# A change to a kernel

A Trainium2 kernel in raw Bass. Each change is traced through the code before it is run; then its result is given, and at the end why.

## The inputs

From the reference program:

~~~python
kernel_name = 'mk_gnn_preln_d2_gnn_r8_5fbe4b'
~~~

The reference program's inputs, by name, type and shape:

~~~text
x: float32 [1250, 512]
src: int32 [40000]
dst: int32 [40000]
edge_attr_512: float32 [40000, 512]
L0_gnn_Wm: float32 [512, 512]
L0_gnn_bm: float32 [512]
L0_gnn_Wu: float32 [512, 1024]
L0_gnn_bu: float32 [512]
L0_gnn_gamma: float32 [512]
L0_gnn_beta: float32 [512]
L1_gnn_W1: float32 [512, 1024]
L1_gnn_b1: float32 [1024]
L1_gnn_W2: float32 [1024, 512]
L1_gnn_b2: float32 [512]
L1_gnn_eps: float32 [1]
~~~

## The kernel

This version passes the check below. Parts that the changes do not touch are left out, as marked.

~~~python
from contextlib import ExitStack
import concourse.bass as bass
from concourse import mybir
F32 = mybir.dt.float32
F32R = mybir.dt.float32r
BF16 = mybir.dt.bfloat16
I32 = mybir.dt.int32
U16 = mybir.dt.uint16
ALU = mybir.AluOpType
ACT = mybir.ActivationFunctionType
AX = mybir.AxisListType
P = 128
SUB = 4
SLOTS = 4
HOTS = 3
SUM_HOTS = 3
TURNS = 2
W = 22
# ... lines 19 to 27 stand in the diff
    HID = W1.shape[1]
    NT = -(-N // P)
    NP = NT * P
    TAIL = N - (NT - 1) * P
    FC = D // P
    KC = HID // P
    GE = SUB * P
    NG = -(-E // GE)
    ETAIL = E - (NG - 1) * GE
    GP = NG + 1
    HB = NT
    KW = HB * W
    AW = NP + W
    SWD = NP + QUAD
    QS = [(0, 512), (512, 512), (1024, 256)]
    NQ = len(QS)
# ... lines 44 to 49 stand in the diff
    H0_AT = list(range(2, 2 + NT))
# ... lines 51 to 62 stand in the diff
    PIECE_AT = FULL + 2
    DEG_AT = PIECE_AT + 6
# ... lines 65 to 68 left out
    assert IN_LOOP <= 2 * NT and HAS_AT + NT <= NG and DEG_AT < OUT_AT
    DEG_BANK = 2
    CHUNK_BANK = [0, 1, 4, 5]
    at = [-(-nc.sbuf_base // 64) * 64]
    def place(name, shape, dt, offset=None):
# ... lines 74 to 79 left out
        return nc.alloc_sbuf_tensor_at(name, shape, dt, offset=offset), offset
    X, x_at = place("X", [P, NT, D], F32)
# ... lines 82 to 84 left out
    A16, a16_at = place("A16", [P, HB, AW], U16)
    aggT, agg_at = place("aggT", [P, FC, SWD], F32)
# ... lines 87 to 90 left out
    WuN, _ = place("WuN", [P, FC, 2 * D], F32, agg_at)
# ... lines 92 to 113 left out
    dst_f, valid, big, hi_f, srel, lo_f, key, tmpf = [place("g_" + name, [P, GE], F32, arc_at + n * GE * 4)[0] for n, name in enumerate(g_names)]
    dst_i, _ = place("dst_i", [P, GE], I32, arc_at + 8 * GE * 4)
    src_i, _ = place("src_i", [P, GE], I32, arc_at + 9 * GE * 4)
# ... lines 117 to 123 left out
    idxT = {n: place("T_" + n, [P, SUB, GP], F32)[0] for n in ("srel", "lo", "hi", "dE")}
# ... lines 125 to 135 left out
    iotaF, _ = place("iotaF", [P, P], F32)
    iotaP, _ = place("iotaP", [P, 256, 2], BF16)
    ident, _ = place("ident", [P, P], F32)
    gammaB, _ = place("gammaB", [P, D], F32)
    buB, bu_at = place("buB", [P, D], F32)
# ... lines 141 to 146 left out
    bmC, _ = place("bmC", [P, FC], F32)
    b1C, _ = place("b1C", [P, KC], F32)
    epsC, epsC_at = place("epsC", [P, 1], F32)
    eps1, _ = place("eps1", [P, 1], F32)
    warm, _ = place("warm", [P, 1], F32, epsC_at)
    m4, _ = place("m4", [P, 4], F32)
    offs, _ = place("offs", [P, 4], U16)
    offrow, _ = place("offrow", [1, NG * 4], U16)
# ... lines 155 to 172 left out
    assert at[0] <= nc.sbuf_usable_end, at[0] - nc.sbuf_usable_end
    ctx = ExitStack()
    with ctx:
        ps = ctx.enter_context(nc.psum_tensor("ps", [P, 8, 512], F32))
        def sem(name):
            return ctx.enter_context(nc.semaphore(name))
# ... lines 179 to 185 stand in the diff
        consts = sem("consts")
        conv = sem("conv")
        counts_done = sem("counts_done")
        deg_mm = sem("deg_mm")
        counts_zero = sem("counts_zero")
        ct_done = sem("ct_done")
# ... lines 192 to 199 left out
        g_ready = sem("g_ready")
        gen_add = sem("gen_add")
# ... lines 202 to 208 stand in the diff
        h1T_mm = sem("h1T_mm")
        h1_ready = sem("h1_ready")
# ... lines 211 to 219 left out
        lo_ready = sem("lo_ready")
        hotK_ready = sem("hotK_ready")
# ... lines 222 to 228 stand in the diff
        low0_ready = sem("low0_ready")
        most_ready = sem("most_ready")
        nb2_ready = sem("nb2_ready")
        nb_ready = sem("nb_ready")
        o_aggr = sem("o_aggr")
# ... lines 234 to 240 stand in the diff
        piece_ready = sem("piece_ready")
        prep = sem("prep")
# ... lines 243 to 248 left out
        small_in = sem("small_in")
# ... lines 250 to 253 left out
        sums_zero = sem("sums_zero")
# ... lines 255 to 263 left out
        ve_ready = sem("ve_ready")
        w1_in = sem("w1_in")
        w2_in = sem("w2_in")
        wm_in = sem("wm_in")
        wu1_in = sem("wu1_in")
        wu2_in = sem("wu2_in")
        wuT_done = sem("wuT_done")
        wuT_mm = sem("wuT_mm")
        x1_aggr = sem("x1_aggr")
        x1_ready = sem("x1_ready")
        x1_stats = sem("x1_stats")
        x_in = sem("x_in")
# ... lines 276 to 278 left out
        ea_in = [sem(f"ea_in{s}") for s in range(SLOTS)]
        xt_in = [sem(f"xt_in{i}") for i in range(TB)]
        block = ctx.enter_context(nc.Block())
        edge_g = edge[0:(NG - 1) * GE, :].rearrange("(g h p j) d -> g p h j d", h=2, p=P, j=2)
        edge_tail = edge[(NG - 1) * GE:E, :].rearrange("(p j) d -> p j d", j=2)
        TP = ETAIL // 2
        GEN = NG * (1 + HB)
        @block.sync
        def _(sp):
            sp.wait_ge(pads_set, 2)
            for t, a in ((dst_i, dst), (src_i, src)):
                sp.dma_start(t[0:NG - 1, :], a[0:(NG - 1) * GE].rearrange("(g e) -> g e", e=GE)).then_inc(idx_in, 16)
# ... lines 291 to 304 stand in the diff
                if n < NG - 1:
# ... lines 306 to 316 stand in the diff
                                sp.dma_start(genE[:].rearrange("p (h j) d -> p h j d", h=2),
                                             edge_g[bass.ds(g, 1)].rearrange("g p h j d -> (g p) h j d")).then_inc(gen_ea_in, 16)
# ... lines 319 to 322 left out
            sp.dma_start(betaB[:], beta.rearrange("(a d) -> a d", a=1).broadcast_to([P, D])).then_inc(late_in, 16)
            sp.wait_ge(deg_step, 3 + NT)
            sp.dma_start(b2B[:], b2.rearrange("(a d) -> a d", a=1).broadcast_to([P, D])).then_inc(late_in, 16)
# ... lines 326 to 339 left out
            for b in range(NT):
                rows = P if b < NT - 1 else TAIL
                sp.wait_ge(y_done, b + 1)
                sp.dma_start(out[b * P:b * P + rows, :], U[0:rows, b, :]).then_inc(stored, 16)
            sp.wait_ge(stored, 16 * NT)
        @block.gpsimd
# ... lines 346 to 369 stand in the diff
                pool.wait_ge(hi0_ready, b + 1)
                pool.wait_ge(hT_mm, b + 1)
                nc.gpsimd.tensor_tensor(Hl[:, b, :], X[:, b, :], Hh[:, b, :].bitcast(F32), ALU.subtract).then_inc(low0_ready, 1)
            def add_sums_of(n):
                _, loaded = nc.values_load_multi_w_load_instructions(
                    offrow[0:1, n * 4:n * 4 + 2].bitcast(I32), engines=(mybir.EngineType.Pool,), min_val=0, max_val=(NP << 16) - 1,
                    skip_runtime_bounds_check_because="a pair of least indices of nodes")
                for half, first in enumerate((loaded[0] & 0xFFFF, loaded[0] >> 16)):
                    first = nc.s_assert_within(first, 0, NP - 1, skip_runtime_bounds_check_because="each is the least of indices of nodes")
                    cols = aggT[:, :, bass.ds(first, W)]
                    if half == 0:
                        pool.wait_ge(turned_out, n + 1)
                    if n > 0 or half > 0:
                        pool.wait_ge(early_step, n * 2 + half)
                    sums = turned_sums[n % TURNS][:].rearrange("p (f q) -> p f q", f=FC)[:, :, half * QUAD:half * QUAD + W]
                    nc.gpsimd.tensor_tensor(cols, sums, cols, ALU.add).then_inc(early_step, 1)
            pool.wait_ge(offs_in, 16)
            pool.wait_ge(sums_zero, 1)
# ... lines 388 to 406 left out
            with pool.Fori(0, NT) as b:
                t = U[:, bass.ds(b, 1), :]
                nc.gpsimd.tensor_tensor(t, t, b2B[:].rearrange("p (a d) -> p a d", a=1), ALU.add).then_inc(res_step, 1)
                pool.wait_ge(res_step, b * 3 + 1)
                nc.gpsimd.tensor_tensor(t, t, Hh[:, bass.ds(b, 1), :].bitcast(F32), ALU.add).then_inc(res_step, 1)
                pool.wait_ge(res_step, b * 3 + 2)
# ... lines 413 to 419 stand in the diff
                nc.scalar.copy(Wu1T[:, k, :] if k < FC else Wu2T[:, k - FC, :], ps[:, 6 + n % 2, :]).then_inc(wuT_done, 1)
# ... lines 421 to 432 stand in the diff
                    act.wait_ge(turned, n - TURNS + 1)
                nc.scalar.copy(packed_sums[n % TURNS][:], ps[:, n % 2, 0:D // 2]).then_inc(packed_out, 1)
            def turned_copy(n):
# ... lines 436 to 438 left out
                nc.scalar.copy(turned_sums[n % TURNS][:], ps[:, 2 + n % 2, 0:D // 2]).then_inc(turned_out, 1)
            def h0(b):
                if b == 0:
                    act.wait_ge(nb_ready, 1)
                nc.scalar.activation(X[:, b, :], X[:, b, :], ACT.Relu, bias=nb0[:, b:b + 1], scale=rs0[:, b:b + 1]).then_inc(h0_ready, 1)
            def transposed_h0(b):
                act.wait_ge(hT_mm, b + 1)
                nc.scalar.copy(U[:, b, :], ps[:, ASIDE_BANK["transpose", b], :]).then_inc(hT_done, 1)
# ... lines 447 to 455 stand in the diff
                    act.wait_ge(add_step, 2 * NG)
                if q == 1:
                    act.wait_ge(piece_mm, c + 1)
                if q == 2:
                    act.wait_ge(piece_mm, 2 * NT)
# ... lines 461 to 469 stand in the diff
                if 0 < n <= EARLY:
                    turned_copy(n - 1)
                if n - 1 in ASIDE:
# ... lines 473 to 480 stand in the diff
                    if H0_AT[b] == n:
                        h0(b)
                    if HH_AT[b] == n:
# ... lines 484 to 490 stand in the diff
            for i in range(NG - CONV_AT, len(PIECES)):
                piece_conv(i)
# ... lines 493 to 496 left out
            with act.If(large > COUNT_MAX):
                for c in range(NT):
                    ins = nc.scalar.copy(AR[:, c, :], A16[:, c, 0:NP])
                ins.then_inc(extra_conv, 1)
                act.wait_ge(extra_add, NQ)
            def full_conv(c):
                nc.scalar.copy(AR[:, c, :], A16[:, c, 0:NP]).then_inc(conv, 1)
            def h0_again(b):
# ... lines 505 to 507 left out
                nc.scalar.activation(h0t[b % TB][:], xt[b % TB][:], ACT.Relu, bias=nb0[:, b:b + 1], scale=rs0[:, b:b + 1]).then_inc(h0t_ready, 1)
# ... lines 509 to 511 left out
            def h1(b):
                act.wait_ge(nb2_ready, b + 1)
                act.wait_ge(piece_mm, 2 * NT + b + 1)
                nc.scalar.activation(X[:, b, :], U[:, b, :], ACT.Relu, bias=nb[:, b:b + 1], scale=rs2[:, b:b + 1]).then_inc(h1_ready, 1)
            def h1_high(b):
                act.wait_ge(h1_ready, b + 1)
                nc.scalar.copy(Hh[:, b, :], X[:, b, :]).then_inc(hi1_ready, 1)
            def h1T(b):
                act.wait_ge(h1T_mm, b + 1)
                act.wait_ge(c_mm, b + 1)
                nc.scalar.activation(aggT[:, :, b * P:(b + 1) * P], ps[:, 6 + b % 2, :].rearrange("p (f n) -> p f n", f=FC),
                                     ACT.Copy, scale=eps1[:, 0:1]).then_inc(h1T_done, 1)
# ... lines 524 to 536 left out
            def hidden(start, cols, n):
                for k in range(KC):
                    act.wait_ge(hid_mm, n * KC + k + 1)
                    nc.scalar.activation(hid[:, k, bass.ds(start, cols)], ps[:, CHUNK_BANK[k % 4], 0:cols], ACT.Relu,
                                         bias=b1C[:, k:k + 1]).then_inc(hid_done, 1)
# ... lines 542 to 545 left out
        def _(dve):
            V = nc.vector
            count = [0]
            def step(ins):
                count[0] += 1
                ins.then_inc(prep, 1)
                dve.wait_ge(prep, count[0])
            V.memset(ps[:, 0:2, 0:256], 0.0).then_inc(banks_zero, 1)
            dve.wait_ge(consts, 2)
            V.tensor_scalar(ident[:], iotaF[:], pid[:, 0:1], None, ALU.is_equal).then_inc(ident_ready, 1)
            dve.wait_ge(idx_in, 64)
            G = slice(0, NG)
            def halves(t):
# ... lines 559 to 588 stand in the diff
                n1 = idxT["srel"][:, :, n:n + 1].broadcast_to([P, SUB, W])
                V.tensor_tensor(oneD[n % SUM_HOTS][:], iotaF[:, 0:W].rearrange("p (a n) -> p a n", a=1).broadcast_to([P, SUB, W]), n1,
                                ALU.is_equal).then_inc(hotD_ready, 1)
            def pair_hots(p, hot, width, name, ready):
                if p >= HOTS:
                    dve.wait_ge(counts_done, 2 * (p - HOTS + 1))
                groups = min(2, NG - 2 * p)
                halves_of = 2 * groups
                iota = iotaP[:, 0:width].rearrange("p (a c) j -> p a c j", a=1).broadcast_to([P, halves_of, width, 2])
                mine = pairT[name][:, 2 * p:2 * p + groups].rearrange("p g h (a j) -> p (g h) a j", a=1).broadcast_to([P, halves_of, width, 2])
                V.tensor_tensor(hot[p % HOTS][:, 0:groups].rearrange("p g h c j -> p (g h) c j"), iota, mine, ALU.is_equal).then_inc(ready, 1)
            def key_hots(p):
                pair_hots(p, oneK, KW, "key", hotK_ready)
            def source_hots(p):
                pair_hots(p, oneS, P, "lo", hotS_ready)
# ... lines 604 to 609 left out
            def add_counts(m, half, first):
                cols = A16[:, :, bass.ds(first, W)]
                if half == 0:
                    dve.wait_ge(counts_done, m + 1)
                if m > 0 or half > 0:
                    dve.wait_ge(add_step, m * 2 + half)
                V.tensor_tensor(cols, ps[:, 4 + m % 2, half * KW:(half + 1) * KW].rearrange("p (h w) -> p h w", w=W), cols, ALU.add).then_inc(add_step, 1)
            def turn_blocks(n):
# ... lines 618 to 622 left out
                V.transpose(turned_sums[n % TURNS][:], ps[:, n % 2, 0:D // 2]).then_inc(blocks_turned, 1)
            def add_sums_of(n, half, first):
                cols = aggT[:, :, bass.ds(first, W)]
                if half == 0:
                    dve.wait_ge(blocks_turned, n + 1 - EARLY)
                if n == EARLY and half == 0:
                    dve.wait_ge(early_step, 2 * EARLY)
                else:
                    dve.wait_ge(sum_step, (n - EARLY) * 2 + half)
                sums = turned_sums[n % TURNS][:].rearrange("p (h k w) -> p h k w", h=2, w=QUAD)[:, half, :, 0:W]
                V.tensor_tensor(cols, sums, cols, ALU.add).then_inc(sum_step, 1)
            def bias_out():
# ... lines 635 to 640 stand in the diff
                if c > 1:
                    dve.wait_ge(fold_step, c - 1)
                here = A16[:, c, 0:NP]
# ... lines 644 to 646 left out
                before = A16[:, 0, 0:NP] if c == 1 else acc[:]
                V.tensor_tensor(Dsum[:] if c == HB - 1 else acc[:], before, here, ALU.add).then_inc(fold_step, 1)
            def degrees():
                dve.wait_ge(deg_mm, 1)
                V.tensor_reduce(most1_f[0:1, 0:1], ps[0:1, DEG_BANK, 256:256 + P], AX.X, ALU.max).then_inc(most_ready, 1)
# ... lines 652 to 657 left out
            def has_bias(b):
# ... lines 659 to 662 left out
                V.scalar_tensor_tensor(U[:, b, :], cbB[:], has[:, b:b + 1], U[:, b, :], ALU.mult, ALU.add).then_inc(deg_step, 1)
            def piece_out(q, f):
# ... lines 665 to 675 stand in the diff
            for b in range(NT):
                V.bn_stats(stats[:, b, :], X[:, b, :]).then_inc(ln0, 1)
# ... lines 678 to 681 left out
            V.tensor_scalar(ve[:], mv[:, :, 1], EPS, None, ALU.add).then_inc(ve_ready, 1)
            dve.wait_ge(offs_in, 16)
# ... lines 684 to 691 stand in the diff
                    turn_blocks(n - 1)
# ... lines 693 to 695 left out
                for m in COUNTS[n]:
                    first = count_first
                    add_counts(m, 0, first[0])
                    ahead = m // 2 + HOTS - 1
# ... lines 700 to 715 left out
                if n == 2:
                    dve.wait_ge(rs_ready, 1)
                    V.scalar_tensor_tensor(nb0[:], mv[:, :, 0], -1.0, rs0[:], ALU.mult, ALU.mult).then_inc(nb_ready, 1)
                if n - 1 in ASIDE:
                    kind, k = ASIDE[n - 1]
# ... lines 721 to 727 left out
                if n == FOLD_AT + HB // 2:
                    dve.wait_ge(fold_step, HB - 1)
                    V.tensor_reduce(most[:], Dsum[:], AX.X, ALU.max).then_inc(fold_step, 1)
                if n == DEG_AT:
                    degrees()
                if HAS_AT <= n < HAS_AT + NT:
# ... lines 734 to 743 stand in the diff
                            with dve.Fori(0, NG) as g:
                                dve.wait_ge(gen_mm, b * GEN + g + 1)
                                for j in range(SUB):
                                    last = V.tensor_scalar(genD[:, j, :], iotaF[:], idxT["dE"][:, j, bass.ds(g, 1)], None, ALU.is_equal)
                                last.then_inc(gen_hot, 1)
                                dve.wait_ge(gen_mm, b * GEN + g + 2)
                                V.tensor_tensor(aggT[:, :, bass.ds(b * P, P)], ps[:, 7, :].rearrange("p (f n) -> p f n", f=FC),
                                                aggT[:, :, bass.ds(b * P, P)], ALU.add).then_inc(gen_add, 1)
                                dve.wait_ge(gen_add, b * GEN + g + 1)
                            with dve.Fori(0, HB) as h:
                                V.tensor_scalar(idxT["hit"][:, :, 0:NG], idxT["hi"][:, :, 0:NG], 0.0, None, ALU.is_equal).then_inc(gen_step, 1)
                                with dve.Fori(0, NG) as g:
                                    dve.wait_ge(gen_step, b * (2 * HB + 2) + h * 2 + 1)
                                    dve.wait_ge(gen_mm, b * GEN + NG + h * NG + g + 1)
                                    for j in range(SUB):
                                        V.tensor_scalar(genS[:, j, :], iotaP[:, 0:P, 0], idxT["lo"][:, j, bass.ds(g, 1)], None, ALU.is_equal)
                                        last = V.tensor_scalar(genK[:, j, :], iotaP[:, 0:P, 0], idxT["dE"][:, j, bass.ds(g, 1)],
                                                               idxT["hit"][:, j, bass.ds(g, 1)], ALU.is_equal, ALU.mult)
                                    last.then_inc(gen_hot, 1)
                                    dve.wait_ge(gen_mm, b * GEN + NG + h * NG + g + 2)
                                    V.tensor_tensor(A16[:, bass.ds(h, 1), bass.ds(b * P, P)], ps[:, 7, 0:P].rearrange("p (a d) -> p a d", a=1),
                                                    A16[:, bass.ds(h, 1), bass.ds(b * P, P)], ALU.add).then_inc(gen_add, 1)
                                    dve.wait_ge(gen_add, b * GEN + NG + h * NG + g + 1)
                                V.tensor_scalar(idxT["hi"][:, :, 0:NG], idxT["hi"][:, :, 0:NG], -1.0, None, ALU.add).then_inc(gen_step, 1)
                                dve.wait_ge(gen_step, b * (2 * HB + 2) + h * 2 + 2)
                            V.tensor_scalar(idxT["hi"][:, :, 0:NG], idxT["hi"][:, :, 0:NG], float(HB), None, ALU.add).then_inc(gen_step, 1)
                            V.tensor_scalar(idxT["dE"][:, :, 0:NG], idxT["dE"][:, :, 0:NG], float(-P), None, ALU.add).then_inc(gen_step, 1)
                            dve.wait_ge(gen_step, (b + 1) * (2 * HB + 2))
# ... lines 772 to 781 left out
            def extra(layer):
                done = layer * NQ * NT
                for q, (start, cols) in enumerate(QS):
                    for c in range(NT):
# ... lines 786 to 788 left out
                        V.tensor_tensor(rest[:, 0:cols], A16[:, c, start:start + cols], AR[:, c, start:start + cols].bitcast(F32), ALU.subtract).then_inc(extra_ready, 1)
# ... lines 790 to 838 left out
            def x1_variance(b):
                dve.wait_ge(x1_aggr, b + 1)
                V.tensor_scalar(ve2[:, b:b + 1], mv2[:, b, 1:2], EPS, None, ALU.add).then_inc(ve2_ready, 1)
            def shift(b):
                dve.wait_ge(rs2_ready, b + 1)
                V.scalar_tensor_tensor(nb[:, b:b + 1], mv2[:, b, 0:1], -1.0, rs2[:, b:b + 1], ALU.mult, ALU.mult).then_inc(nb2_ready, 1)
            def low_h1(b):
                dve.wait_ge(hi1_ready, b + 1)
                dve.wait_ge(h1T_mm, b + 1)
                V.tensor_tensor(Hl[:, b, :], X[:, b, :], Hh[:, b, :].bitcast(F32), ALU.subtract).then_inc(split1, 1)
            dve.wait_ge(late_in, 48)
# ... lines 850 to 873 left out
            for b in range(NT):
                dve.wait_ge(y_mm, b + 1)
                dve.wait_ge(res_step, 3 * b + 3)
                rows = P if b < NT - 1 else TAIL
                V.tensor_tensor(U[0:rows, b, :], ps[0:rows, 6 + b % 2, :], U[0:rows, b, :], ALU.add).then_inc(y_done, 1)
        @block.tensor
# ... lines 880 to 918 stand in the diff
                s, h = n % SLOTS, n % SUM_HOTS
                pe.wait_ge(hotD_ready, n + 1)
                pe.wait_ge(ea_in[s], 16 * (n // SLOTS + 1))
                if 2 <= n < EARLY + 2:
                    pe.wait_ge(packed_out, n - 1)
                elif n >= 2:
                    pe.wait_ge(blocks_turned, n - 1 - EARLY)
                if n < EARLY:
                    for j in range(2):
                        for g in range(2):
                            for q in range(2):
                                rows = (q * 2 + g) * QUAD
                                data = ea[s][:, g * 2 + j, :].rearrange("p (c q d) -> p q c d", c=2, q=2)[:, q]
                                to = ps[rows:rows + W, n % 2, 0:256]
                                last = T.matmul(to.rearrange("p (c d) -> p c d", c=2), oneD[h][:, g * 2 + j, :], data,
                                                start=j == 0, stop=j == 1)
                else:
                    for g in range(2):
                        for j in range(2):
                            data = ea[s][:, g * 2 + j, :].rearrange("p (k q e) -> p q k e", k=FC, q=FC)
                            for q in range(FC):
                                to = ps[q * QUAD:q * QUAD + W, n % 2, g * P:(g + 1) * P]
# ... lines 941 to 960 left out
            def degree_products():
                pe.wait_ge(fold_step, HB)
# ... lines 963 to 971 left out
            def u1(b, first):
                pe.wait_ge(hT_done, b + 1)
                for f in range(first, first + 2):
                    last = T.matmul(ps[:, ASIDE_BANK["u1", b], :], U[:, b, f * P:(f + 1) * P], Wu1T[:, f, :], start=f == 0, stop=f == FC - 1)
                if first == 2:
                    last.then_inc(u1_mm, 1)
            def bank_free(what):
                kind, k = what
                if kind == "product" and k < FC:
# ... lines 981 to 988 stand in the diff
                    pe.wait_ge(u1_done, k + 1)
            def aside(kind, k):
                order = ASIDE_ORDER.index((kind, k))
                if order >= 2:
# ... lines 993 to 1002 stand in the diff
                    u1(k, 0)
            def bank(chunk, f, cols):
                if chunk == "A":
                    return ps[:, CHUNK_BANK[f], 0:cols]
                first = {"B": 2, "C": 6, "E": 2, "D": 0}[chunk]
                return ps[:, first + f // 2, (f % 2) * 256:(f % 2) * 256 + cols]
            NODES = {"A": QS[0], "D": QS[2], "E": QS[2], "B": (QS[1][0], 256), "C": (QS[1][0] + 256, 256)}
            def piece(i):
# ... lines 1011 to 1019 left out
                start, cols = QS[q]
                for f in range(FC):
# ... lines 1022 to 1026 left out
                    to = bank("D", f, cols) if q == 2 else ps[:, 4 + f, 0:cols]
# ... lines 1028 to 1031 left out
            for n in range(NG):
# ... lines 1033 to 1039 left out
                if n - 1 in U_AT:
                    u1(U_AT.index(n - 1), 2)
                if n in ASIDE:
                    aside(*ASIDE[n])
                if n == GEN_AT:
                    pe.wait_ge(prep, PREP_ALL)
                    uncovered = pe.value_load(nunc[0:1, 0:1], min_val=0, max_val=2 * E)
# ... lines 1047 to 1052 stand in the diff
                                pe.wait_ge(gen_ea_in, 16 * (b * NG + g) + 16)
                                pe.wait_ge(gen_hot, b * GEN + g + 1)
                                for f in range(FC):
                                    for j in range(SUB):
                                        last = T.matmul(ps[:, 7, f * P:(f + 1) * P], genE[:, j, f * P:(f + 1) * P], genD[:, j, :], start=j == 0, stop=j == SUB - 1)
                                last.then_inc(gen_mm, 1)
                            with pe.Fori(0, HB * NG) as g:
# ... lines 1060 to 1068 left out
            def extra(layer):
                done = layer * NQ * NT
                for q, (start, cols) in enumerate(QS):
                    if q > 0:
                        pe.wait_ge(extra_add, layer * NQ + q)
                    for c in range(NT):
                        pe.wait_ge(extra_ready, done + q * NT + c + 1)
                        for f in range(FC):
                            to, rows = ps[:, CHUNK_BANK[f], 0:cols], slice(f * P, (f + 1) * P)
# ... lines 1078 to 1087 left out
            def times_A(b, chunk):
                pe.wait_ge(split1, b + 1)
                pe.wait_ge(conv, b + 1)
                start, cols = NODES[chunk]
                for f in range(FC):
                    to, rows = bank(chunk, f, cols), slice(f * P, (f + 1) * P)
# ... lines 1094 to 1193 left out
    for i, (shape, dtype) in enumerate(_OUTS):
# ... lines 1195 to 1199 left out
~~~

## The check

Each version is built for the chip and then run in the instruction-level simulator with its race detector on. The run must end, and the outputs must be finite and agree with the reference within bounds. A version can fail by a data race, a semaphore race, a deadlock, NaN or inf, wrong values, a read of memory that it has not written, or a refusal by the build. The simulator fills memory that was never written with NaN and refuses most reads of bytes that still belong to an earlier tile.

## Change 1, to the kernel above

~~~diff
--- before.py
+++ after.py
@@ -19,9 +19,10 @@
 QUAD = 32
 EPS = 1e-5
 COUNT_MAX = 4096
-PREP_OFFS = 9
-PREP_KEYS = 16
-PREP_ALL = 18
+PREP_SPANS = 4
+PREP_KEYS = 11
+PREP_OFFS = 15
+PREP_ALL = 17
 def gnn_kernel(nc, x, src, dst, edge, Wm, bm, Wu, bu, gamma, beta, W1, b1, W2, b2, eps, out):
     N, D = x.shape
     E = edge.shape[0]
@@ -44,6 +45,7 @@
     WU_ORDER = list(range(FC, 2 * FC)) + list(range(FC))
     assert ETAIL % 2 == 0 and ETAIL <= GE // 2 and D == GE and FC == 4 and sum(n for _, n in QS) == NP
     assert len(QS) == 3 and QS[2][1] * 2 == 512 and KW <= 256 and NT == 10
+    EAGER = 2
     COUNTED = [min(NG, (4 * (n + 1) + 2) // 3) for n in range(NG)]
     COUNTS = [list(range(COUNTED[n - 1] if n else 0, COUNTED[n])) for n in range(NG)]
     FULL = COUNTED.index(NG)
@@ -51,12 +53,13 @@
     T_AT = [4, 5, 6, 10, 11, 15, 16, 20, 21, 25]
     U_AT = [7, 12, 17, 22, 27, 32, 37, 42, 47, 52]
     HH_AT = [FULL - 3 + b for b in range(NT)]
-    ASIDE = {0: ("product", FC - 1), 1: ("product", FC), 2: ("indices", 3), 3: ("indices", 4)}
+    ASIDE = {n: ("product", EAGER + n) for n in range(FC + 1 - EAGER)}
     ASIDE |= {T_AT[b]: ("transpose", b) for b in range(NT)} | {U_AT[b]: ("u1", b) for b in range(NT)}
-    ASIDE_ORDER = [("product", k) for k in range(FC - 1)] + [ASIDE[n] for n in sorted(ASIDE)]
+    ASIDE_ORDER = [("product", k) for k in range(EAGER)] + [ASIDE[n] for n in sorted(ASIDE)]
     ASIDE_BANK = {what: 6 + n % 2 for n, what in enumerate(ASIDE_ORDER)}
     GEN_AT = 29
-    assert len(ASIDE) == 4 + 2 * NT and U_AT[-1] + 2 < FULL and GEN_AT not in ASIDE and GEN_AT - 1 not in ASIDE
+    SMALL_AT = 16
+    assert len(ASIDE) == FC + 1 - EAGER + 2 * NT and U_AT[-1] + 2 < FULL and GEN_AT not in ASIDE and GEN_AT - 1 not in ASIDE
     EARLY = FULL + 1
     FOLD_AT = FULL + 1
     CONV_AT = FULL + 1
@@ -179,7 +182,9 @@
         add_step = sem("add_step")
         agg_done = sem("agg_done")
         banks_zero = sem("banks_zero")
+        bm_in = sem("bm_in")
         bmB_done = sem("bmB_done")
+        bu_in = sem("bu_in")
         c_mm = sem("c_mm")
         cb_done = sem("cb_done")
         centered = sem("centered")
@@ -202,7 +207,10 @@
         gen_ea_in = sem("gen_ea_in")
         gen_hot = sem("gen_hot")
         gen_mm = sem("gen_mm")
+        gen_out = sem("gen_out")
+        gen_prep = sem("gen_prep")
         gen_step = sem("gen_step")
+        gen_turned = sem("gen_turned")
         h0_ready = sem("h0_ready")
         h0t_ready = sem("h0t_ready")
         h1T_done = sem("h1T_done")
@@ -222,7 +230,6 @@
         ident_ready = sem("ident_ready")
         idxT_done = sem("idxT_done")
         idxT_mm = sem("idxT_mm")
-        idxT_out = sem("idxT_out")
         idx_in = sem("idx_in")
         late_in = sem("late_in")
         ln0 = sem("ln0")
@@ -234,7 +241,6 @@
         o_stats = sem("o_stats")
         o_sum = sem("o_sum")
         offs_in = sem("offs_in")
-        outside_ready = sem("outside_ready")
         pads_set = sem("pads_set")
         past_large = sem("past_large")
         piece_mm = sem("piece_mm")
@@ -291,14 +297,6 @@
                 sp.dma_start(t[NG - 1:NG, 0:ETAIL], a[(NG - 1) * GE:E].rearrange("(g e) -> g e", g=1)).then_inc(idx_in, 16)
             sp.dma_start(WuN[:, :, 0:D], Wu[:, 0:D].rearrange("(o p) i -> p o i", p=P)).then_inc(wu1_in, 16)
             sp.dma_start(WmN[:], Wm.rearrange("(m p) i -> p m i", p=P)).then_inc(wm_in, 16)
-            sp.wait_ge(pads_set, 3)
-            sp.dma_start(X[:, 0:NT - 1, :], x[0:(NT - 1) * P, :].rearrange("(b p) d -> p b d", p=P)).then_inc(x_in, 16)
-            sp.dma_start(X[0:TAIL, NT - 1, :], x[(NT - 1) * P:N, :]).then_inc(x_in, 16)
-            sp.dma_start(buB[:], bu.rearrange("(a d) -> a d", a=1).broadcast_to([P, D])).then_inc(small_in, 16)
-            sp.dma_start(bmC[:], bm.rearrange("(m p) -> p m", p=P), allow_slow_non_contiguous=True).then_inc(small_in, 16)
-            sp.dma_start(b1C[:], b1.rearrange("(k p) -> p k", p=P), allow_slow_non_contiguous=True).then_inc(small_in, 16)
-            sp.dma_start(epsC[:], eps.rearrange("(a d) -> a d", a=1).broadcast_to([P, 1])).then_inc(small_in, 16)
-            sp.dma_start(gammaB[:], gamma.rearrange("(a d) -> a d", a=1).broadcast_to([P, D])).then_inc(late_in, 16)
             for n in range(NG):
                 if n >= SLOTS:
                     sp.wait_ge(sums_done, n - SLOTS + 1)
@@ -306,11 +304,24 @@
                     sp.dma_start(ea[n % SLOTS][:].rearrange("p (h j) d -> p h j d", h=2), edge_g[n]).then_inc(ea_in[n % SLOTS], 16)
                 else:
                     sp.dma_start(ea[n % SLOTS][0:TP, 0:2, :], edge_tail).then_inc(ea_in[n % SLOTS], 16)
+                if n == 1:
+                    sp.wait_ge(pads_set, 3)
+                    sp.dma_start(X[:, 0:NT - 1, :], x[0:(NT - 1) * P, :].rearrange("(b p) d -> p b d", p=P)).then_inc(x_in, 16)
+                    sp.dma_start(X[0:TAIL, NT - 1, :], x[(NT - 1) * P:N, :]).then_inc(x_in, 16)
+                    sp.dma_start(bmC[:], bm.rearrange("(m p) -> p m", p=P), allow_slow_non_contiguous=True).then_inc(bm_in, 16)
+                if n == SLOTS - 1:
+                    sp.dma_start(buB[:], bu.rearrange("(a d) -> a d", a=1).broadcast_to([P, D])).then_inc(bu_in, 16)
+                if n == SMALL_AT:
+                    sp.dma_start(b1C[:], b1.rearrange("(k p) -> p k", p=P), allow_slow_non_contiguous=True).then_inc(small_in, 16)
+                if n == SMALL_AT + 4:
+                    sp.dma_start(epsC[:], eps.rearrange("(a d) -> a d", a=1).broadcast_to([P, 1])).then_inc(small_in, 16)
+                if n == SMALL_AT + 8:
+                    sp.dma_start(gammaB[:], gamma.rearrange("(a d) -> a d", a=1).broadcast_to([P, D])).then_inc(late_in, 16)
                 if n == GEN_AT + 2:
                     sp.wait_ge(prep, PREP_ALL)
-                    sp.wait_ge(idxT_out, 2)
                     uncovered = sp.value_load(nunc[0:1, 0:1], min_val=0, max_val=2 * E)
                     with sp.If(uncovered > 0):
+                        sp.wait_ge(gen_turned, 2)
                         with sp.Fori(0, NT) as b:
                             with sp.Fori(0, NG - 1) as g:
                                 sp.wait_ge(gen_mm, b * GEN + g + 1)
@@ -346,24 +357,16 @@
         def _(pool):
             nc.gpsimd.memset(dst_i[:], NP - 1).then_inc(pads_set, 1)
             nc.gpsimd.memset(src_i[:], 0).then_inc(pads_set, 1)
-            nc.gpsimd.memset(X[:, NT - 1, :], 0.0).then_inc(pads_set, 1)
             nc.gpsimd.iota(iotaF[:], [[1, P]], base=0, channel_multiplier=0, allow_small_or_imprecise_dtypes=True).then_inc(consts, 1)
             nc.gpsimd.iota(pid[:], [[1, 1]], base=0, channel_multiplier=1, allow_small_or_imprecise_dtypes=True).then_inc(consts, 1)
-            nc.gpsimd.iota(iotaP[:], [[1, 256], [0, 2]], base=0, channel_multiplier=0, allow_small_or_imprecise_dtypes=True).then_inc(consts, 1)
             nc.gpsimd.memset(mhalf[:], -0.5).then_inc(consts, 1)
             nc.gpsimd.memset(onesF[:], 1.0).then_inc(consts, 1)
             nc.gpsimd.memset(offs[:], 0).then_inc(consts, 1)
-            nc.gpsimd.memset(A16[:].bitcast(I32), 0).then_inc(counts_zero, 1)
-            pool.wait_ge(small_in, 64)
+            nc.gpsimd.memset(X[:, NT - 1, :], 0.0).then_inc(pads_set, 1)
+            nc.gpsimd.iota(iotaP[:], [[1, 256], [0, 2]], base=0, channel_multiplier=0, allow_small_or_imprecise_dtypes=True).then_inc(consts, 1)
+            pool.wait_ge(bm_in, 16)
             nc.gpsimd.tensor_copy(bmB[:], bmC[:].rearrange("p (m a) -> p m a", a=1).broadcast_to([P, FC, P])).then_inc(bmB_done, 1)
-            G = slice(0, NG)
-            pool.wait_ge(prep, PREP_KEYS)
-            nc.gpsimd.tensor_scalar(valid[G, :], dst_f[G, :], 1.0, None, ALU.add).then_inc(outside_ready, 1)
-            pool.wait_ge(outside_ready, 1)
-            nc.gpsimd.tensor_tensor(big[G, :], valid[G, :], big[G, :], ALU.mult).then_inc(outside_ready, 1)
-            pool.wait_ge(outside_ready, 2)
-            nc.gpsimd.tensor_scalar(big[G, :], big[G, :], 1.0, None, ALU.subtract).then_inc(outside_ready, 1)
-            pool.wait_ge(consts, 4)
+            pool.wait_ge(consts, 3)
             pool.wait_ge(ve_ready, 1)
             nc.gpsimd.tensor_tensor(rs0[:], ve[:], mhalf[:], ALU.pow).then_inc(rs_ready, 1)
             def low_h0(b):
@@ -413,7 +416,9 @@
                 nc.gpsimd.tensor_tensor(t, t, Hl[:, bass.ds(b, 1), :].bitcast(F32), ALU.add).then_inc(res_step, 1)
         @block.scalar
         def _(act):
-            act.dma_start(WuN[:, :, D:], Wu[:, D:].rearrange("(o p) i -> p o i", p=P)).then_inc(wu2_in, 16)
+            for half in range(2):
+                cols = slice(D + half * D // 2, D + (half + 1) * D // 2)
+                act.dma_start(WuN[:, :, cols], Wu[:, cols].rearrange("(o p) i -> p o i", p=P)).then_inc(wu2_in, 16)
             def wuT(n):
                 k = WU_ORDER[n]
                 act.wait_ge(wuT_mm, n + 1)
@@ -421,12 +426,15 @@
             def product_out(k):
                 act.wait_ge(ct_mm, k + 1)
                 nc.scalar.copy(CT[:, k, :], ps[:, ASIDE_BANK["product", k], :]).then_inc(ct_done, 1)
+            def zero_counts(first, last):
+                words = A16[:, first:last, :].bitcast(F32)
+                nc.scalar.activation(words, iotaF[:, 0:1].rearrange("p (a b) -> p a b", a=1).broadcast_to(list(words.shape)), ACT.Copy,
+                                     scale=0.0).then_inc(counts_zero, 1)
+            act.wait_ge(consts, 1)
+            zero_counts(0, HB // 2)
             for n in range(2 * FC):
                 wuT(n)
-            act.wait_ge(consts, 1)
-            nc.scalar.activation(aggT[:], iotaF[:, 0:1].rearrange("p (a b) -> p a b", a=1).broadcast_to([P, FC, SWD]), ACT.Copy, scale=0.0).then_inc(sums_zero, 1)
-            act.wait_ge(prep, PREP_OFFS)
-            act.dma_start(offrow[:].rearrange("a (g k) -> a g k", k=4), offs[0:NG, :]).then_inc(offs_in, 16)
+            zero_counts(HB // 2, HB)
             def packed_copy(n):
                 act.wait_ge(sums_done, n + 1)
                 if n >= TURNS:
@@ -447,9 +455,6 @@
             def high_h0(b):
                 act.wait_ge(h0_ready, b + 1)
                 nc.scalar.copy(Hh[:, b, :], X[:, b, :]).then_inc(hi0_ready, 1)
-            def indices_out(q, name):
-                act.wait_ge(idxT_mm, q + 1)
-                nc.scalar.copy(idxT[name][:, :, 0:NG], ps[:, ASIDE_BANK["indices", q], 0:SUB * GP].rearrange("p (j g) -> p j g", j=SUB)[:, :, 0:NG]).then_inc(idxT_out, 1)
             def piece_conv(i):
                 q, c = PIECES[i]
                 if i == 0:
@@ -461,9 +466,11 @@
                 start, cols = QS[q]
                 nc.scalar.copy((ARd if q == 2 else ARc)[:, c, :], A16[:, c, start:start + cols]).then_inc(piece_ready, 1)
             product_out(0)
-            act.wait_ge(consts, 5)
-            product_out(1)
-            product_out(2)
+            act.wait_ge(prep, PREP_OFFS)
+            act.dma_start(offrow[:].rearrange("a (g k) -> a g k", k=4), offs[0:NG, :]).then_inc(offs_in, 16)
+            nc.scalar.activation(aggT[:], iotaF[:, 0:1].rearrange("p (a b) -> p a b", a=1).broadcast_to([P, FC, SWD]), ACT.Copy, scale=0.0).then_inc(sums_zero, 1)
+            for k in range(1, EAGER):
+                product_out(k)
             for n in range(NG):
                 if n < EARLY:
                     packed_copy(n)
@@ -473,8 +480,6 @@
                     kind, k = ASIDE[n - 1]
                     if kind == "product" and k < FC:
                         product_out(k)
-                    elif kind == "indices":
-                        indices_out(k, ("hi", "dE")[k - 3])
                     elif kind == "transpose":
                         transposed_h0(k)
                 for b in range(NT):
@@ -484,7 +489,7 @@
                         high_h0(b)
                 if CONV_AT <= n < CONV_AT + 2 * NT:
                     piece_conv(n - CONV_AT)
-            act.wait_ge(small_in, 64)
+            act.wait_ge(small_in, 32)
             nc.scalar.activation(eps1[:], epsC[:], ACT.Copy, bias=1.0).then_inc(eps_ready, 1)
             act.wait_ge(eps_ready, 1)
             nc.scalar.activation(warm[:], onesF[:], ACT.Gelu).then_inc(eps_ready, 1)
@@ -559,30 +564,31 @@
                 return t[G, :].rearrange("g (h p) -> g h p", h=2)
             step(V.tensor_copy(dst_f[G, :], dst_i[G, :]))
             step(V.tensor_reduce(m4[G, 0:2], halves(dst_f), AX.X, ALU.min))
-            dve.wait_ge(consts, 6)
+            step(V.tensor_tensor(halves(srel), halves(dst_f), m4[G, 0:2].rearrange("g (h a) -> g h a", a=1).broadcast_to([NG, 2, GE // 2]), ALU.subtract))
+            step(V.tensor_scalar(hi_f[G, :].bitcast(I32), src_i[G, :], 7, None, ALU.logical_shift_right))
+            assert count[0] == PREP_SPANS
+            step(V.tensor_scalar(src_i[G, :], src_i[G, :], P - 1, None, ALU.bitwise_and))
+            step(V.tensor_copy(hi_f[G, :], hi_f[G, :].bitcast(I32)))
+            step(V.scalar_tensor_tensor(key[G, :], hi_f[G, :], float(W), srel[G, :], ALU.mult, ALU.add))
+            step(V.tensor_scalar(tmpf[G, :], srel[G, :], float(W), 4096.0, ALU.is_ge, ALU.mult))
+            step(V.tensor_tensor(key[G, :], key[G, :], tmpf[G, :], ALU.add))
+            step(V.tensor_copy(lo_f[G, :], src_i[G, :]))
+            dve.wait_ge(consts, 5)
             step(V.tensor_copy(offs[G, 0:2], m4[G, 0:2]))
-            step(V.tensor_tensor(halves(srel), halves(dst_f), m4[G, 0:2].rearrange("g (h a) -> g h a", a=1).broadcast_to([NG, 2, GE // 2]), ALU.subtract))
+            assert count[0] == PREP_KEYS
             step(V.tensor_scalar(valid[G, :], dst_f[G, :], float(N), None, ALU.is_lt))
             step(V.scalar_tensor_tensor(big[G, :], srel[G, :], float(W), valid[G, :], ALU.is_ge, ALU.mult))
             step(V.tensor_reduce(m4[G, 2:3], big[G, :], AX.X, ALU.add))
             step(V.tensor_copy(offs[G, 2:3], m4[G, 2:3]))
-            step(V.tensor_scalar(hi_f[G, :].bitcast(I32), src_i[G, :], 7, None, ALU.logical_shift_right))
             assert count[0] == PREP_OFFS
-            step(V.tensor_scalar(src_i[G, :], src_i[G, :], P - 1, None, ALU.bitwise_and))
-            step(V.tensor_copy(hi_f[G, :], hi_f[G, :].bitcast(I32)))
-            step(V.tensor_copy(lo_f[G, :], src_i[G, :]))
-            step(V.scalar_tensor_tensor(key[G, :], hi_f[G, :], float(W), srel[G, :], ALU.mult, ALU.add))
-            step(V.tensor_scalar(tmpf[G, :], srel[G, :], float(W), 4096.0, ALU.is_ge, ALU.mult))
-            step(V.tensor_tensor(key[G, :], key[G, :], tmpf[G, :], ALU.add))
-            step(V.memset(idxT["hit"][:], 0.0))
-            assert count[0] == PREP_KEYS
-            for q, name in enumerate(("srel", "key", "lo")):
+            def index_table(q, name):
                 dve.wait_ge(idxT_mm, q + 1)
                 turned_table = ps[:, 2 + q, 0:SUB * GP].rearrange("p (j g) -> p j g", j=SUB)[:, :, 0:NG]
                 if name == "srel":
                     V.tensor_copy(idxT[name][:, :, 0:NG], turned_table).then_inc(idxT_done, 1)
                 else:
                     V.tensor_copy(pairT[name][:, 0:NG].rearrange("p g h j -> p (h j) g"), turned_table).then_inc(idxT_done, 1)
+                dve.wait_ge(idxT_done, q + 1)
             def sums_hots(n):
                 if n >= SUM_HOTS:
                     dve.wait_ge(sums_done, n - SUM_HOTS + 1)
@@ -635,6 +641,8 @@
                 dve.wait_ge(ct_mm, FC + 1)
                 V.tensor_copy(cbB[:], ps[:, ASIDE_BANK["product", FC], :]).then_inc(cb_done, 1)
             def u1(b):
+                if b == 0:
+                    dve.wait_ge(bu_in, 16)
                 dve.wait_ge(u1_mm, b + 1)
                 V.tensor_tensor(U[:, b, :], ps[:, ASIDE_BANK["u1", b], :], buB[:], ALU.add).then_inc(u1_done, 1)
             def fold(c):
@@ -665,11 +673,15 @@
                 start, cols = QS[q]
                 part = aggT[:, f, start:start + cols]
                 V.tensor_tensor(part, ps[:, 4 + f, 0:cols], part, ALU.add).then_inc(agg_done, 1)
-            dve.wait_ge(idxT_done, 3)
-            dve.wait_ge(consts, 3)
+            index_table(0, "srel")
             for n in range(SUM_HOTS):
                 sums_hots(n)
-            for p in range(HOTS - 1):
+            dve.wait_ge(consts, 6)
+            index_table(1, "key")
+            key_hots(0)
+            index_table(2, "lo")
+            source_hots(0)
+            for p in range(1, HOTS - 1):
                 key_hots(p)
                 source_hots(p)
             dve.wait_ge(x_in, 32)
@@ -684,8 +696,7 @@
             step(V.tensor_reduce(nunc_f[0:1, 0:1], offrow[:].rearrange("a (g k) -> a k g", k=4)[:, 2, :], AX.X, ALU.add))
             step(V.tensor_copy(nunc[0:1, 0:1], nunc_f[0:1, 0:1]))
             assert count[0] == PREP_ALL
-            dve.wait_ge(counts_zero, 1)
-            dve.wait_ge(small_in, 64)
+            dve.wait_ge(counts_zero, 2)
             count_first, sum_first = offsets(0), None
             for n in range(NG):
                 if n > EARLY:
@@ -734,10 +745,20 @@
                     has_bias(n - HAS_AT)
                 if n == GEN_AT:
                     dve.wait_ge(add_step, COUNTED[n] * 2)
-                    dve.wait_ge(idxT_out, 2)
                     uncovered = dve.value_load(nunc[0:1, 0:1], min_val=0, max_val=2 * E)
                     with dve.If(uncovered > 0):
                         dve.wait_ge(early_step, n * 2)
+                        V.tensor_scalar(valid[G, :], dst_f[G, :], 1.0, None, ALU.add).then_inc(gen_prep, 1)
+                        V.memset(idxT["hit"][:], 0.0).then_inc(gen_out, 1)
+                        dve.wait_ge(gen_prep, 1)
+                        V.tensor_tensor(big[G, :], valid[G, :], big[G, :], ALU.mult).then_inc(gen_prep, 1)
+                        dve.wait_ge(gen_prep, 2)
+                        V.tensor_scalar(big[G, :], big[G, :], 1.0, None, ALU.subtract).then_inc(gen_prep, 1)
+                        for q, name in enumerate(("hi", "dE")):
+                            dve.wait_ge(gen_turned, q + 1)
+                            turned_table = ps[:, 6 + q, 0:SUB * GP].rearrange("p (j g) -> p j g", j=SUB)[:, :, 0:NG]
+                            V.tensor_copy(idxT[name][:, :, 0:NG], turned_table).then_inc(gen_out, 1)
+                        dve.wait_ge(gen_out, 3)
                         V.tensor_copy(idxT["lo"][:, :, 0:NG], pairT["lo"][:, 0:NG].rearrange("p g h j -> p (h j) g")).then_inc(lo_ready, 1)
                         dve.wait_ge(lo_ready, 1)
                         with dve.Fori(0, NT) as b:
@@ -880,39 +901,40 @@
         def _(pe):
             T = nc.tensor
             pe.wait_ge(ident_ready, 1)
-            pe.wait_ge(wu2_in, 16)
             def transpose_wu(n):
                 k = WU_ORDER[n]
                 for o in range(FC):
                     last = T.transpose(ps[:, 6 + n % 2, o * P:(o + 1) * P], WuN[:, o, k * P:(k + 1) * P], ident[:])
                 last.then_inc(wuT_mm, 1)
             for n in range(2 * FC):
+                if n == 0 or n == FC // 2:
+                    pe.wait_ge(wu2_in, 16 * (n // (FC // 2) + 1))
                 if n == FC:
                     pe.wait_ge(wu1_in, 16)
                 if n >= 2:
                     pe.wait_ge(wuT_done, n - 1)
                 transpose_wu(n)
-            pe.wait_ge(wuT_done, 2 * FC)
             def product(k):
+                if k < 2:
+                    pe.wait_ge(wuT_done, 2 * FC - 1 + k)
                 if k == FC:
                     pe.wait_ge(bmB_done, 1)
                 for m in range(FC):
                     last = T.matmul(ps[:, ASIDE_BANK["product", k], :], WmN[:, m, k * P:(k + 1) * P] if k < FC else bmB[:, m, :], Wu2T[:, m, :],
                                     start=m == 0, stop=m == FC - 1)
                 last.then_inc(ct_mm, 1)
-            def transpose_indices(mine, to):
+            def transpose_indices(mine, to, ready):
                 for j in range(SUB):
                     cols = slice((j // 2) * (GE // 2) + j % 2, (j // 2 + 1) * (GE // 2), 2)
                     last = T.transpose(ps[:, to, j * GP:j * GP + NG], mine[0:NG, cols], ident[0:NG, 0:NG])
-                last.then_inc(idxT_mm, 1)
+                last.then_inc(ready, 1)
             pe.wait_ge(wm_in, 16)
             product(0)
             pe.wait_ge(prep, PREP_KEYS)
             for q, mine in enumerate((srel, key, lo_f)):
-                transpose_indices(mine, 2 + q)
-            product(1)
-            pe.wait_ge(ct_done, 1)
-            product(2)
+                transpose_indices(mine, 2 + q, idxT_mm)
+            for k in range(1, EAGER):
+                product(k)
             pe.wait_ge(idxT_done, 3)
             pe.wait_ge(banks_zero, 1)
             def sums(n):
@@ -981,8 +1003,6 @@
                     pe.wait_ge(ct_done, k + 1)
                 elif kind == "product":
                     pe.wait_ge(cb_done, 1)
-                elif kind == "indices":
-                    pe.wait_ge(idxT_out, k - 2)
                 elif kind == "transpose":
                     pe.wait_ge(hT_done, k + 1)
                 else:
@@ -993,10 +1013,6 @@
                     bank_free(ASIDE_ORDER[order - 2])
                 if kind == "product":
                     product(k)
-                elif kind == "indices":
-                    if k == 4:
-                        pe.wait_ge(outside_ready, 3)
-                    transpose_indices((hi_f, big)[k - 3], ASIDE_BANK[kind, k])
                 elif kind == "transpose":
                     transpose_h0(k)
                 else:
@@ -1047,6 +1063,10 @@
                     with pe.If(uncovered > 0):
                         for what in ASIDE_ORDER[:ASIDE_ORDER.index(ASIDE[max(k for k in ASIDE if k < GEN_AT)]) + 1][-2:]:
                             bank_free(what)
+                        pe.wait_ge(gen_prep, 3)
+                        for q, mine in enumerate((hi_f, big)):
+                            transpose_indices(mine, 6 + q, gen_turned)
+                        pe.wait_ge(gen_out, 3)
                         T.sem_inc(gen_mm, 1)
                         with pe.Fori(0, NT) as b:
                             with pe.Fori(0, NG) as g:
~~~

### Trace

1. The diff, hunk by hunk.
 - Constants: PREP_SPANS 4, PREP_KEYS 11, PREP_OFFS 15, PREP_ALL 17.
 - Schedule: EAGER = 2, new ASIDE entries for products 2 to 4, and SMALL_AT = 16.
 - Semaphores: `bm_in`, `bu_in`, `gen_out`, `gen_prep` and `gen_turned` are added; `idxT_out` and `outside_ready` go.
 - SP: the X, bm, bu, b1, eps and gamma loads move into the edge loop.
 - Pool: the A16 memset and the `big` arithmetic go, and the const order changes.
 - ACT: Wu's second half is loaded by two DMAs on `wu2_in`. A16 is zeroed in two halves, and the offs DMA and the aggT zeroing move.
 - DVE: prep is reordered, `index_table` is interleaved with the hots, and the fallback prepares its own tables.
 - PE: new `wu2_in` waits, new `wuT_done` waits, and fallback index transposes in banks 6 and 7.

2. Prep counts. The steps are dst_f, m4, srel and hi_f shift, which makes 4. Then and, hi_f copy, key, tmpf, key add, lo_f and offs make 11. Then valid, big, reduce and offs make 15. The two nunc steps make 17. Every assert holds. `key` at step 7 reads hi_f from step 6 and srel from step 3, and each `step` waits for its own completion.

3. Consts. Pool's increments are now iotaF 1, pid 2, mhalf 3, onesF 4, offs 5, iotaP 6. `ident` waits for 2, `pow` for 3 and the offs copy for 5; DVE waits for 6 before `key_hots(0)`. ACT lost `act.wait_ge(consts, 5)` and later reads onesF for `warm`. Is that read unordered? ACT runs `act.wait_ge(prep, PREP_OFFS)`, and DVE reaches prep 11 only after `dve.wait_ge(consts, 5)`. The chain covers onesF and the offs memset.

4. A16 zeroing. AW = 1280 + 22 = 1302 two-byte elements, which is 651 words, so the fp32 view divides evenly. The input is iotaF column 0, which is 0, times scale 0. ACT waits for consts 1 first. Halves 0:5 and 5:10 give `counts_zero` 2, and DVE waits for 2 before the first add_counts. The removed memset had no wait in front of it beyond queue order, so a slightly later write meets no earlier occupant that the printed lines show.

5. X and small loads. SP waits `pads_set` 3 at n = 1 before both X DMAs, so the pad memset precedes the tail DMA. `bm_in` guards bmB, and `bu_in` guards DVE's first u1. `small_in` now has exactly two DMAs and is waited at 32. `late_in` has gamma, beta and b2, waited at 48 in total. These waits all take the full sum.

6. Wu load, ACT side: `for half in range(2)` with `act.dma_start(WuN[:, :, cols], ...).then_inc(wu2_in, 16)`. With D = 512, half 0 covers columns 512:768 and half 1 covers 768:1024. Nothing stands between the two issues, so both are in flight together. The semaphore's total is 32.

7. Wu load, PE side: `if n == 0 or n == FC // 2: pe.wait_ge(wu2_in, 16 * (n // (FC // 2) + 1))`. At n = 0 the wait is for 16, and transpose_wu(0) reads k = 4, columns 512:640. At n = 1, k = 5 reads 640:768. At n = 2 the wait is for 32, and k = 6 reads 768:896. At n = 3, k = 7 reads 896:1024. The column split matches; n = 4 to 7 use `wu1_in`.

8. Can the wait for 16 be met without half 0 landing? Each DMA contributes up to 16 single increments from engines that finish independently. Twelve from half 0 and four from half 1 also make 16. The Trainium skill's DMA page says that two DMAs in flight sharing one semaphore can let such a threshold pass early, and that completion is not FIFO per issuing engine. Issuing both from ACT therefore gives no order. Before the change one DMA fed `wu2_in`, so 16 was complete. The wait for 32 is sound; the wait for 16 is not.

9. Does another wait close it? Before n = 0 PE has only `ident_ready`, which concerns DVE's ident. ACT's zero_counts(0, 5) follows the issue of both DMAs and waits on neither. No line orders half 1's issue after half 0's completion. The suspicion stands.

10. Banks 6 and 7. product(0) waits `wuT_done` 7, which frees bank 6 and has all of Wu2T written; product(1) waits 8 for bank 7. ASIDE_ORDER is products 0 to 4, then transpose 0. Product 2 takes bank 6 after `ct_done` 1, product 3 takes bank 7 after 2, and product 4 takes bank 6 after 3. This agrees with `bank_free`.

11. index_table. Tables 0, 1 and 2 come from banks 2, 3 and 4, each after `idxT_mm` q+1, and each copy is waited through `idxT_done` q+1 before its hots. PE waits for `idxT_done` 3 before sums. No cycle arises: key_hots(0) needs only consts 6, and PE's three transposes need only prep 11.

12. Fallback. DVE raises `gen_prep` to 3 and PE then transposes hi_f and big into banks 6 and 7, already freed. DVE copies both out, making `gen_out` 3 with the hit memset, and PE waits for 3 before using bank 7. SP waits `gen_turned` 2. The order is consistent.

13. Weighing. Arithmetic, banks and moved loads close. The remaining fault is the intermediate threshold on `wu2_in`, where increments of two unordered DMAs can meet one wait. It lies at PE's first Wu transpose, ahead of nearly everything else, and exists on every input. The forecast is a semaphore race there; the same defect might instead surface as a data race on WuN.

Verdict before the run: it fails with a semaphore race (chance of passing: 14 in 100).

### Result

The version failed with a semaphore race.

~~~text
SemaphoreRace: PE (I-5710) waits for semaphore $193 wu2_in >= 16, which can be met by Activation (I-1723) (incremented it to 16) and also by Activation (I-1724) (incremented it to 32): on hardware the wait may pass after either.
~~~

## Trying a fix

Step 8 found it: PE's wait for `wu2_in >= 16` can be met by Activation's I-1723 or I-1724, the two unordered Wu loads whose increments reach 16 and 32. Each half needs its own semaphore; that keeps the early start at half 0.

~~~diff
--- before.py
+++ after.py
@@ -273,5 +273,5 @@
         wm_in = sem("wm_in")
         wu1_in = sem("wu1_in")
-        wu2_in = sem("wu2_in")
+        wu2_in = [sem(f"wu2_in{half}") for half in range(2)]
         wuT_done = sem("wuT_done")
         wuT_mm = sem("wuT_mm")
@@ -419,5 +419,5 @@
             for half in range(2):
                 cols = slice(D + half * D // 2, D + (half + 1) * D // 2)
-                act.dma_start(WuN[:, :, cols], Wu[:, cols].rearrange("(o p) i -> p o i", p=P)).then_inc(wu2_in, 16)
+                act.dma_start(WuN[:, :, cols], Wu[:, cols].rearrange("(o p) i -> p o i", p=P)).then_inc(wu2_in[half], 16)
             def wuT(n):
                 k = WU_ORDER[n]
@@ -909,5 +909,5 @@
             for n in range(2 * FC):
                 if n == 0 or n == FC // 2:
-                    pe.wait_ge(wu2_in, 16 * (n // (FC // 2) + 1))
+                    pe.wait_ge(wu2_in[n // (FC // 2)], 16)
                 if n == FC:
                     pe.wait_ge(wu1_in, 16)
~~~

PE waits at n = 0 for the full 16 of half 0 and at n = 2 for the full 16 of half 1, so every transpose reads landed columns. Of the printed multi-DMA semaphores, `idx_in`, `x_in`, `small_in` and `late_in` are waited at their totals. One more semaphore is allocated. The main risk is a later fault that the first one hid, perhaps in reused storage behind left-out lines; a pass is likely. Chance of passing: 86 in 100.

The patched version passed the check.

The pass confirms that the race is gone and that no fault hid behind it in this check; the patched version was not run on a chip. The patch cures the fault: each half's wait asks for the full count of its own DMA. It adds no order beyond that and gives up only one more semaphore; both loads stay in flight together, and PE can still start after half 0. The printed lines show no other place to mend.

## Why change 1 failed

The Trainium skill's DMA page gives the rule: a DMA's 16 is made of increments from engines that finish independently, so a threshold below the sum of the DMAs in flight on one semaphore does not show that any particular one of them has landed. On a chip the first transpose, with k = 4, could read columns 512:640 too early; that is not run. Before the change one DMA fed the semaphore, so 16 was its full count.

The trace in hindsight. The forecast was right, by the right cause. Step 8 decided it, and step 9 checked for another ordering wait and found none.

The waits that step 5 lists do take full sums: `pads_set` 3, `bm_in` 16, `bu_in` 16, `small_in` 32 and `late_in` 48. SP's earlier `sp.wait_ge(pads_set, 2)` is not among them; it is on one engine's compute increments, and it drew no message.

The message settles that the checker objects to the wait for 16. Steps 10 and 11 on banks and tables agree with the patched version, which leaves those lines unchanged and passes. Step 11 names too few waits: `key_hots(0)` also stands behind `idxT_mm` 2 and `idxT_done` 2, and PE's three transposes also stand behind `wm_in` 16 and `wuT_done` 7. Its conclusion that no cycle arises still holds. The printed text does not show whether the check's inputs enter the fallback, so the pass may not test step 12. Step 4 leans on left-out lines for A16.

To carry over. When several DMAs can be in flight on one semaphore, whether split from one load or not, check every wait below the full sum of their increments: such a threshold does not show that any particular DMA has landed, even when one engine issues them all.
